# A change to a kernel

A Trainium2 kernel in raw Bass. Each change is traced through the code before it is run; then its result is given, and at the end why.

## The inputs

From the reference program:

~~~python
kernel_name = 'mk_macaron_d1_jaxref_r8_326379'
_drawn_inputs = setup_inputs
def setup_inputs(seed: int=0):
    np.random.seed(seed)
    _w = jnp.asarray
    def _L0_attn_setup():
        import jax, jax.numpy as jnp
        import numpy as np
        H = 16
        G = 4
        MAX_POS = 128
        key = jax.random.key(seed)
        ks = jax.random.split(key, 6)
        B, T, D = (8, 128, 128)
        hd = D // H
        s = 0.02
        return {'x': jax.random.normal(ks[0], (B, T, D), jnp.float32), 'Wq': jax.random.normal(ks[1], (D, D), jnp.float32) * s, 'Wk': jax.random.normal(ks[2], (hd * G, D), jnp.float32) * s, 'Wv': jax.random.normal(ks[3], (hd * G, D), jnp.float32) * s, 'Wo': jax.random.normal(ks[4], (D, D), jnp.float32) * s, 'E': jax.random.normal(ks[5], (2 * MAX_POS - 1, hd), jnp.float32) * s}
    _L0_attn_in = _L0_attn_setup()
    def _L0_ffn_setup():
        import jax, jax.numpy as jnp
        import numpy as np
        D_MODEL = 128
        M = 64
        INNER = 16
        key = jax.random.key(seed)
        ks = jax.random.split(key, 9)
        def init(k, shape, fan_in):
            bound = 1.0 / np.sqrt(fan_in)
            return jax.random.uniform(k, shape, jnp.float32, -bound, bound)
        x = jax.random.normal(ks[0], (16, 512, D_MODEL), dtype=jnp.float32)
        Win = init(ks[1], (D_MODEL, M), D_MODEL)
        bin_ = init(ks[2], (M,), D_MODEL)
        W1 = init(ks[3], (M, INNER), 1)
        b1 = init(ks[4], (M, INNER), 1)
        W2 = init(ks[5], (M, INNER), INNER)
        b2 = init(ks[6], (M,), INNER)
        Wout = init(ks[7], (M, D_MODEL), M)
        bout = init(ks[8], (D_MODEL,), M)
        return {'x': x, 'Win': Win, 'bin_': bin_, 'W1': W1, 'b1': b1, 'W2': W2, 'b2': b2, 'Wout': Wout, 'bout': bout}
    _L0_ffn_in = _L0_ffn_setup()
    _d = {'L0_attn_x': _L0_attn_in['x'], 'L0_attn_Wq': _L0_attn_in['Wq'], 'L0_attn_Wk': _L0_attn_in['Wk'], 'L0_attn_Wv': _L0_attn_in['Wv'], 'L0_attn_Wo': _L0_attn_in['Wo'], 'L0_attn_E': _L0_attn_in['E'], 'L0_ffn_Win': _L0_ffn_in['Win'], 'L0_ffn_bin_': _L0_ffn_in['bin_'], 'L0_ffn_W1': _L0_ffn_in['W1'], 'L0_ffn_b1': _L0_ffn_in['b1'], 'L0_ffn_W2': _L0_ffn_in['W2'], 'L0_ffn_b2': _L0_ffn_in['b2'], 'L0_ffn_Wout': _L0_ffn_in['Wout'], 'L0_ffn_bout': _L0_ffn_in['bout']}
    _x0 = _d['L0_attn_x']
    _d['L0_attn_x'] = jax.random.normal(jax.random.fold_in(jax.random.key(seed), 1), (2, 1024, 128), dtype=_x0.dtype)
    del _x0
    return _d
def setup_inputs(seed=0):
    import zlib
    import numpy as np
    out = dict(_drawn_inputs(seed))
    spreads = {}
    factors = {'L0_attn_Wq': 8.0,
     'L0_attn_Wk': 8.0,
     'L0_attn_Wv': 8.0,
     'L0_attn_Wo': 8.0,
     'L0_attn_E': 8.0,
     'L0_ffn_bin_': 8.0}
    for name, (base, spread) in spreads.items():
        noise = np.random.default_rng([zlib.crc32(name.encode()), seed]).standard_normal(out[name].shape)
        drawn = base * np.exp(spread * noise) if base else spread * noise
        out[name] = jnp.asarray(drawn.astype(out[name].dtype))
    for name, factor in factors.items():
        out[name] = (out[name] * factor).astype(out[name].dtype)
    return out
~~~

## The kernel

This version passes the check below. Parts that the changes do not touch are left out, as marked.

~~~python
from contextlib import ExitStack
import concourse.bass as bass
from concourse import mybir
F32 = mybir.dt.float32
BF16 = mybir.dt.bfloat16
ALU = mybir.AluOpType
ACT = mybir.ActivationFunctionType
AX_X = mybir.AxisListType.X
P = 128
B, T, D = 2, 1024, 128
H, G, HD = 16, 4, 8
REACH = 127
NE = 2 * REACH + 1
M, INNER = 64, 16
EPS = 1e-5
NT = B * T // P
QT = T // P
UNITS = B * H // 2
BANK = 512
NEAR = 3 * P
QEW = 256
SLOT = P + T * QEW + P
SETS = 3
QSETS = 5
KSETS = 2
QE_SLOTS = 4
HB = 64
Q_PART = (0, 0, 0, 1, 1, 2)
# ... lines 29 to 35 stand in the diff
ACT_ORDER = ((0, 9, 1, 2, 10, 3, 4, 11, 5, 6, 12, 7, 8),
             (0, 10, 1, 2, 11, 3, 4, 12, 5, 6, 13, 7, 8, 9),
# ... lines 38 to 47 left out
S_LEAD = 11
Q_LEAD = 26
M_LEAD = 3
Q_FIRST = 16
SLOTS = UNITS * QT
AT_SLOT = SLOTS - Q_LEAD
NORM_SLOT = SLOTS - S_LEAD - 1
XNT_SLOT = NORM_SLOT + 2
S_SLOT = XNT_SLOT + 1
RELU_SLOT = S_SLOT + 2
RELUS = (2, 2, 2, 2, 1, 1)
# ... lines 59 to 65 stand in the diff
    t_at, s_at, user = {}, {}, {}
    def t_entry(key, banks):
        i = len(t_at)
        bank = banks[turn[0] % len(banks)]
        turn[0] += 1
        t_at[key] = (i, bank, user.get(bank))
        user[bank] = ("t", i)
    def s_entry(key, bank):
        t = s_at[key] = (len(s_at), bank, user.get(bank))
        user[bank] = ("s", t[0])
    turn, s_turn = [0], [0]
    def s_next(key):
        s_entry(key, S_BANKS[s_turn[0] % 3])
        s_turn[0] += 1
# ... lines 80 to 86 stand in the diff
            t_entry(("at", n - AT_SLOT), banks)
        for t in range(4):
            if 0 <= n < SLOTS:
                t_entry(("exp", n, t), banks)
            if t == 3:
                if (n + M_LEAD) % QT == 0 and 0 <= n + M_LEAD < SLOTS:
                    s_next(("max", (n + M_LEAD) // QT))
                if n % QT == 1 and n > QT:
                    if n < XNT_SLOT:
# ... lines 96 to 133 left out
    quarter = j // 2
    return quarter, quarter % 2, 4 * (quarter // 2) + 2 * (j % 2)
def macaron_attention(nc, x, w_rows, w_channels, E_t, e_masks, k_shift, b_out, out):
    with ExitStack() as ctx:
        def sb(name, shape, dt):
# ... lines 139 to 146 stand in the diff
        x1 = sb("x1", [P, NT, D], F32)
        attn = sb("attn", [P, QT, B * D], F32)
# ... lines 149 to 155 stand in the diff
        w2_c = w_chan[:, 1 + 2 * INNER:1 + 3 * INNER]
        b2_c, wout = w_chan[:, 1 + 3 * INNER:2 + 3 * INNER], w_chan[:, 2 + 3 * INNER:]
        kshift = sb("kshift", [2 * G * HD, 1], F32)
        bout = sb("bout", [P, D], F32)
        minus_half = sb("minus_half", [P, NT], F32)
        zeros = sb("zeros", [2 * QE_SLOTS, P], F32)
        e_mask = sb("e_mask", [P, 3], F32)
        e_rows = sb("e_rows", [P, QEW], BF16)
        bias = sb("bias", [P, SETS, 2, QT, BANK], F32)
        q_set = sb("q_set", [P, QSETS, 2, T], BF16)
        k_set = sb("k_set", [P, KSETS, 2, T], BF16)
# ... lines 167 to 182 left out
        def part(i, cols, dt=F32):
            words = cols if dt == F32 else cols // 2
            v = room[i][:, used[i]:used[i] + words]
            used[i] += words
            assert used[i] <= 2 * QT * BANK
            return v if dt == F32 else v.bitcast(dt)
        def tiles(i, cols=QT * D):
            return part(i, cols).rearrange("p (t d) -> p t d", d=D)
        def parts3(i):
            return part(i, 3 * T, BF16).rearrange("p (s t) -> p s t", s=3)
        xn, xn_t, x_biased = [tiles(1), tiles(2)], [part(1, T), part(2, T)], [tiles(1), tiles(2)]
        x_in = [tiles(0), tiles(2)]
        hidden = qe_stage[:, 0].rearrange("p t w -> p (t w)").rearrange("p (j t) -> p j t", j=4)
# ... lines 196 to 206 stand in the diff
        e_rel, e_rest = e_room[:, 0:QEW], e_room[:, QEW:2 * QEW]
        e_part = e_room[:, 2 * QEW:4 * QEW].bitcast(BF16)[:, 0:3 * QEW].rearrange("p (s w) -> p s w", s=3)
        q32 = [v.rearrange("p t d -> p (t d)") for v in xn]
        q_rest = [v.rearrange("p t d -> p (t d)") for v in x_in]
        k32 = [v.rearrange("p t d -> p (t d)")[0:2 * G * HD, :] for v in x_biased]
        k_rest = [v[0:2 * G * HD, :] for v in xn_t]
        x_loaded = [sem(f"x_loaded{c}") for c in range(2)]
        rows_loaded = sem("rows_loaded")
# ... lines 215 to 224 stand in the diff
        e_ready = sem("e_ready")
        pads_written = sem("pads_written")
# ... lines 227 to 229 left out
        rstd_ready = sem("rstd_ready")
        xn_ready = sem("xn_ready")
# ... lines 232 to 248 left out
        q_scaled = sem("q_scaled")
        k_shifted = sem("k_shifted")
        q_split_step = sem("q_split_step")
        k_split_step = sem("k_split_step")
        q_cut_by_act = sem("q_cut_by_act")
        q_rest_by_pool = sem("q_rest_by_pool")
        k_cut_by_act = sem("k_cut_by_act")
        k_rest_by_pool = sem("k_rest_by_pool")
        v_cleared = sem("v_cleared")
        v_ready = sem("v_ready")
        q_stored = sem("q_stored")
        k_stored = sem("k_stored")
        q_loaded = [sem(f"q_loaded{s}") for s in range(QSETS)]
        k_loaded = [sem(f"k_loaded{s}") for s in range(KSETS)]
# ... lines 263 to 283 left out
        x2_ready = sem("x2_ready")
# ... lines 285 to 296 stand in the diff
            return sum(len(order) for order in DVE_ORDER[:r])
# ... lines 298 to 300 left out
        def wait_bank(eng, entry):
            before = entry[2]
            if before is not None:
                eng.wait_ge(t_freed if before[0] == "t" else s_freed, before[1] + 1)
        @block.sync
# ... lines 306 to 350 stand in the diff
                for q in (h, h + 2):
                    wait(sp, bias_loaded[q], 16 * (u - QE_SLOTS + 1))
                z = 2 * (u % QE_SLOTS) + h
                dst = qe_dram[z, P:P + T * QEW].rearrange("(t p w) -> p t w", p=P, w=QEW)[:, 4 * half:4 * half + 4]
                sp.dma_start(dst, qe_stage[:, h, 4 * half:4 * half + 4, :]).then_inc(qe_stored[quarter], 16)
            def load_skewed(u, quarter):
                h, half = quarter % 2, quarter // 2
                for q in (h, h + 2):
                    sp.wait_ge(qe_stored[q], 16 * u + 16)
                if u >= SETS:
                    sp.wait_ge(t_filled, T_DONE[u - SETS])
                z = 2 * (u % QE_SLOTS) + h
                src = bass.AP(qe_dram.tensor, z * SLOT + P - 1 + 4 * half * P * QEW, [[QEW - 1, P], [P * QEW, 4], [1, NEAR]])
                sp.dma_start(bias[:, u % SETS, h, 4 * half:4 * half + 4, 0:NEAR], src).then_inc(bias_loaded[quarter], 16)
            def max_rows(u):
                sp.wait_ge(max_step, 3 * u + 3)
                for base in (0, HB):
# ... lines 368 to 403 stand in the diff
            for v in range(UNITS):
                if 1 <= v and v + 2 < UNITS:
                    for quarter in range(4):
                        load_skewed(v + 2, quarter)
                if v % 2 == 0 and 4 <= v + 2 < UNITS:
                    load_k((v + 2) // 2)
                if v + 4 < UNITS:
                    load_q(v + 4)
# ... lines 412 to 418 left out
            for c in range(4):
                sp.wait_ge(x_new, 4 + c + 1)
                sp.dma_start(out_dram[:, 4 * c:4 * c + 4, :], xn[c // 2][:, 4 * (c % 2):4 * (c % 2) + 4, :]).then_inc(out_stored, 16)
            sp.wait_ge(out_stored, 64)
        @block.gpsimd
        def _(pool):
            pool.memset(ident[:], 0.0).then_inc(ident_zero, 1)
            pool.wait_ge(ident_zero, 1)
            pool.affine_select(out=ident[:], in_=ident[:], compare_op=ALU.not_equal, fill=1.0, base=0,
# ... lines 428 to 434 stand in the diff
                    pool.wait_ge(var_ready, 2 * r + c + 1)
                    pool.tensor_tensor(rstd[:, cols], var_eps[:, cols], minus_half[:, cols], ALU.pow
                                       ).then_inc(rstd_ready, 1)
# ... lines 438 to 457 stand in the diff
                h, half = quarter % 2, quarter // 2
# ... lines 459 to 463 left out
            def fix(u, quarter):
                h, half = quarter % 2, quarter // 2
                rows = bias[:, u % SETS, h, 4 * half:4 * half + 4, :]
# ... lines 467 to 476 left out
                pool.tensor_tensor(right, right, kept.broadcast_to([P, right.shape[1], P]), ALU.subtract
                                   ).then_inc(bias_fixing, 1)
                pool.wait_ge(bias_fixing, 3 * number + 3)
                pool.affine_select(out=right, in_=right, compare_op=ALU.is_ge, fill=0.0, base=-1,
                                   pattern=[[0, right.shape[1]], [-1, P]], channel_multiplier=1).then_inc(bias_ready, 1)
            def clear_rest(i):
                pool.memset(bias[:, i, :, :, NEAR:BANK], 0.0).then_inc(rest_cleared, 1)
# ... lines 484 to 499 stand in the diff
            for quarter in range(4):
# ... lines 501 to 515 stand in the diff
            for v in range(UNITS):
                ahead = 1 <= v and v + 2 < UNITS
                for quarter in range(4):
                    if v + 3 < UNITS:
# ... lines 520 to 525 left out
            pool.wait_ge(t_filled, T_DONE[UNITS - 3])
# ... lines 527 to 529 left out
            pool.wait_ge(t_filled, T_DONE[UNITS - 2])
            x_biased_of(1, x1[:, QT:2 * QT, :])
        @block.scalar
        def _(act):
# ... lines 534 to 543 left out
            def relus(r, order):
                if order:
                    act.wait_ge(s_by_act, r + 1)
                    if r == 2:
                        for quarter in range(4):
                            act.wait_ge(qe_stored[quarter], 16 * UNITS)
                        act.wait_ge(q_last_ready, 4 * UNITS)
                for j in order:
                    if j < PE_UNITS[r]:
# ... lines 553 to 555 left out
                        dst, done = hidden[:, n % 4, :], h_by_act
                    else:
                        room_no = j - PE_UNITS[r]
                        if r:
                            act.wait_ge(g_step, dve_units_before(r - 1)
                                        + DVE_ORDER[r - 1].index(PE_UNITS[r - 1] + room_no) + 1)
# ... lines 562 to 582 stand in the diff
            relus(0, ACT_ORDER[0])
            xn_t_copy(1)
            s_copy(1)
# ... lines 586 to 592 stand in the diff
                u = j // QT
                quarter, h, qt = qe_tile(j % QT)
                act.wait_ge(t_filled, number + 1)
                wait(act, qe_stored[quarter], 16 * u)
                wait(act, q_last_ready, 4 * (u - 1) + quarter + 1)
                act.copy(qe_stage[:, h, qt:qt + 2, :].rearrange("p t w -> p (t w)"), ps[:, from_bank, :]).then_inc(t_freed, 1)
            def exponents(n, t):
# ... lines 600 to 603 left out
                act.activation(probs[:, 4 * (n % 2) + t, :], ps[:, from_bank, :], ACT.Exp).then_inc(t_freed, 1)
            def copy_out(u):
# ... lines 606 to 608 left out
                act.copy(o_raw[:], ps[:, OUT_BANK, :]).then_inc(o_copied, 1)
            def attention_rows(c):
                number, from_bank, _ = T_AT["at", c]
                act.wait_ge(t_filled, number + 1)
                dst = at_t[:, c * BANK:(c + 1) * BANK].rearrange("p (t e q) -> p e t q", t=4, e=2)
                act.copy(dst, ps[:, from_bank, :].rearrange("p (e t q) -> p e t q", e=2, t=4)).then_inc(t_freed, 1)
            def slot(n):
                if Q_FIRST <= n + Q_LEAD < SLOTS:
# ... lines 617 to 622 stand in the diff
                    if t == 2:
# ... lines 624 to 627 left out
                if n == XNT_SLOT:
# ... lines 629 to 648 stand in the diff
            dst = at_t[:, 0:BANK].rearrange("p (t e q) -> p e t q", t=4, e=2)
            act.copy(dst, ps[:, 0, :].rearrange("p (e t q) -> p e t q", e=2, t=4)).then_inc(at_by_act, 1)
            xn_t_copy(5)
            s_copy(3)
# ... lines 653 to 660 stand in the diff
                    if f == 0 and c == 0:
                        dve.wait_ge(x_loaded[b], 16)
# ... lines 663 to 667 left out
                    for t in range(4 * c, 4 * c + 4):
                        dve.bn_stats(stats[:, QT * b + t, :], src[:, t, :]).then_inc(stats_ready, 1)
                statistics(0)
                for c in range(2):
                    if c == 0:
                        statistics(1)
                    for t in range(4 * c, 4 * c + 4):
                        dve.wait_ge(stats_ready, QT * r + t + 1)
                        dve.bn_aggr(mean_var[:, QT * b + t, :], stats[:, QT * b + t, :]).then_inc(mean_ready, 1)
# ... lines 677 to 722 left out
            def residual(r, dst):
                b = r % B
                dve.wait_ge(x_biased_ready, r + 1)
                for c in range(2):
                    dve.wait_ge(y_in_psum, 2 * r + c + 1)
                    dve.scalar_tensor_tensor(out=flat(dst[:, 4 * c:4 * c + 4, :]), in0=ps[:, FFN_OUT[r][c], :], scalar=0.5,
                                             in1=flat(x_biased[b][:, 4 * c:4 * c + 4, :]),
                                             op0=ALU.mult, op1=ALU.add).then_inc(x_new, 1)
            def split(parts, value, rest, step):
                dve.tensor_copy(parts[0][:, 0, :], value[0]).then_inc(step, 1)
                dve.wait_ge(step, 1)
                dve.tensor_tensor(rest[0], value[0], parts[0][:, 0, :], ALU.subtract).then_inc(step, 1)
# ... lines 735 to 749 stand in the diff
            layer_norm(1, x_in[1])
# ... lines 751 to 757 left out
            dve.wait_ge(q_scaled, 2)
            split(q_split, q32, q_rest, q_split_step)
            dve.wait_ge(e_loaded, 48)
            dve.tensor_copy(e_rev[:, NE:QEW], e_rev[:, NE - 1:NE]).then_inc(e_step, 1)
            dve.wait_ge(e_step, 1)
            dve.tensor_scalar(e_rel, e_rev, e_rev[:, 0:1], None, ALU.subtract).then_inc(e_step, 1)
# ... lines 764 to 770 left out
            dve.tensor_tensor(e_part[:, 2, :], e_rest, e_part[:, 1, :], ALU.subtract).then_inc(e_step, 1)
            dve.wait_ge(e_step, 6)
            dve.tensor_scalar(e_rows[:], e_part[:, 0, :], e_mask[:, 0:1], None, ALU.mult).then_inc(e_ready, 1)
            for i in (1, 2):
                dve.wait_ge(e_ready, i)
                dve.scalar_tensor_tensor(out=e_rows[:], in0=e_part[:, i, :], scalar=e_mask[:, i:i + 1], in1=e_rows[:],
                                         op0=ALU.mult, op1=ALU.add).then_inc(e_ready, 1)
            hidden_sum(1)
            g_total(1)
            place_v(0)
            dve.wait_ge(k_shifted, 2)
            split(k_split, k32, k_rest, k_split_step)
# ... lines 783 to 789 stand in the diff
                h, qt, _ = score_tile(sc, t)
# ... lines 791 to 799 left out
                else:
                    dve.tensor_reduce(far_max[:, par, tile:tile + 1], ps[:, from_bank, :], AX_X, ALU.max).then_inc(s_freed, 1)
# ... lines 802 to 805 left out
            def max_parts(u):
                number, from_bank, _ = S_AT["max", u]
                rows = ps[0:2 * QT, from_bank, 0:P]
# ... lines 809 to 818 left out
            def normalise(u):
# ... lines 820 to 828 left out
                for h in range(2):
                    cols = D * b + HD * (2 * (u % QT) + h)
                    dst = attn[:].rearrange("p (t c) d -> p c t d", c=2)[:, :, :, cols:cols + HD]
                    dve.tensor_tensor(dst, o[:, h, :, :, 0:HD], r[:, h].broadcast_to([P, 2, 4, HD]),
                                      ALU.mult).then_inc((attn_ready, s_freed)[h], 1)
            def add_attention(b, c, from_bank, done):
                cols = flat(x1_of[b][:, 4 * c:4 * c + 4, :])
                dve.tensor_tensor(cols, ps[:, from_bank, :], cols, ALU.add).then_inc(done, 1)
            def slot(n):
                for t in range(4):
# ... lines 839 to 847 left out
                    if 0 <= n + S_LEAD < SLOTS:
# ... lines 849 to 854 stand in the diff
                if n == XNT_SLOT:
# ... lines 856 to 860 left out
            for n in range(-S_LEAD, SLOTS + 2):
                slot(n)
            dve.wait_ge(at_in_psum, 2)
            dst = at_t[:, BANK:T].rearrange("p (t e q) -> p e t q", t=4, e=2)
            dve.tensor_copy(dst, ps[:, 1, :].rearrange("p (e t q) -> p e t q", e=2, t=4)).then_inc(at_by_dve, 1)
# ... lines 866 to 875 left out
        def _(pe):
            def transposes(r):
                b = r % B
                for c in range(2):
                    for t in range(4 * c, 4 * c + 4):
                        pe.wait_ge(xn_ready, QT * r + t + 1)
                        last = pe.transpose(ps[:, NORM_BANKS[r][c], P * (t % 4):P * (t % 4) + P], xn[b][:, t, :], ident[:])
# ... lines 883 to 887 left out
            def bottleneck(r):
                b = r % B
                copied(r if r < B else r + B)
                for h in range(2):
                    last = pe.matmul(ps[M * h:M * h + M, FFN_S[r], :], win, xn_t[b][:, h * BANK:(h + 1) * BANK],
                                     start=True, stop=True)
                last.then_inc(s_in_psum, 1)
            def hidden_sum(r, units):
                for j in units:
# ... lines 897 to 899 left out
                    pe.matmul(ps[:, FFN_HIDDEN[r], :], w2_diag[:, j, :], hidden[:, n % 4, :],
                              start=(j == 0), stop=(j == PE_UNITS[r] - 1)).then_inc(h_used, 1)
            def widen(r):
                b = r % B
                pe.wait_ge(g_ready, r + 1)
                for t in range(QT):
                    rows = slice(M * (t // 4), M * (t // 4) + M)
                    last = pe.matmul(ps[:, FFN_OUT[r][t // 4], P * (t % 4):P * (t % 4) + P],
# ... lines 908 to 924 stand in the diff
            transposes(0)
            pe.wait_ge(rows_loaded, 16)
# ... lines 927 to 930 left out
            pe.wait_ge(channels_loaded, 16)
# ... lines 932 to 938 stand in the diff
                u, s, g = j // QT, j // QT % QSETS, j % 2
                quarter, h, qt = qe_tile(j % QT)
                rows = slice(HB * g, HB * g + KS)
                if j % QT == 0:
                    pe.wait_ge(q_loaded[s], 16 * Q_LOADS * (u // QSETS + 1))
                wait_bank(pe, entry)
                for i in range(2):
                    last = pe.matmul(ps[:, entry[1], QEW * i:QEW * i + QEW], q_set[rows, s, h, P * (qt + i):P * (qt + i) + P],
                                     e_rows[rows, :], start=True, stop=True)
                last.then_inc(t_filled, 1)
            def scores(sc, t, g):
# ... lines 950 to 953 left out
                rows = slice(HB * g, HB * g + KS)
# ... lines 955 to 1038 left out
            def slot(n):
# ... lines 1040 to 1051 left out
                for t in range(4):
                    if t == 3:
# ... lines 1054 to 1059 left out
                        if n in (AT_SLOT + 2, AT_SLOT + 3):
                            c = n - AT_SLOT - 2
                            pe.wait_ge(t_freed, T_AT["at", c][0] + 1)
                            entry = S_AT["proj", c]
# ... lines 1064 to 1069 stand in the diff
                if n == S_SLOT:
                    bottleneck(2)
# ... lines 1072 to 1074 left out
            pe.wait_ge(q_scaled, 2)
            pe.wait_ge(k_shifted, 2)
            pe.wait_ge(e_ready, 3)
# ... lines 1078 to 1092 stand in the diff
            pe.wait_ge(s_freed, S_AT["out", UNITS - 1][0] + 1)
            for c in range(2):
# ... lines 1095 to 1103 left out
def kernel(L0_attn_x, L0_attn_Wq, L0_attn_Wk, L0_attn_Wv, L0_attn_Wo, L0_attn_E, L0_ffn_Win, L0_ffn_bin_,
# ... lines 1105 to 1109 left out
    E = np.asarray(L0_attn_E)
    win, wq, wk, wv, wo = (np.asarray(L0_ffn_Win), np.asarray(L0_attn_Wq).T, np.asarray(L0_attn_Wk).T,
# ... lines 1112 to 1115 left out
    for base in (0, HB):
# ... lines 1117 to 1124 left out
        "k_shift": np.concatenate([np.tile(E[NE - 1], G), np.tile(E[0], G)])[:, None],
# ... lines 1126 to 1137 left out
~~~

## The check

Each version is built for the chip and then run in the instruction-level simulator with its race detector on. The run must end, and the outputs must be finite and agree with the reference within bounds. A version can fail by a data race, a semaphore race, a deadlock, NaN or inf, wrong values, a read of memory that it has not written, or a refusal by the build. The simulator fills memory that was never written with NaN and refuses most reads of bytes that still belong to an earlier tile.

## Change 1, to the kernel above

~~~diff
--- before.py
+++ after.py
@@ -29,7 +29,6 @@
 K_PART = (0, 1, 2, 0, 1, 0)
 KS = HD * len(Q_PART)
 KM = KS + 3
-QD = 3 * HD
 PE_UNITS = (9, 10, 6, 9)
 ACT_UNITS = 4
 OWN_UNITS = tuple(INNER - n - ACT_UNITS for n in PE_UNITS)
@@ -59,7 +58,7 @@
 SUM_SLOT = RELU_SLOT + len(RELUS)
 assert sum(RELUS) == len(ACT_ORDER[2]) and SUM_SLOT < SLOTS
 OUT_BANK = 1
-T_EARLY, T_BANKS, T_LATE = (0, 1, 3), (0, 2, 3, 4), (0, 2, 3)
+T_EARLY, T_BANKS, T_LATE = (0, 3), (0, 2, 3, 4), (0, 2, 3)
 S_BANKS = (5, 6, 7)
 LATE_BANK = 4
 def rings():
@@ -80,7 +79,7 @@
     for j in range(Q_FIRST):
         t_entry(("qe", j), T_EARLY)
     for n in range(-S_LEAD, SLOTS + 2):
-        banks = T_BANKS if n < XNT_SLOT else T_LATE
+        banks = T_EARLY if n < 0 else T_BANKS if n < XNT_SLOT else T_LATE
         if Q_FIRST <= n + Q_LEAD < SLOTS:
             t_entry(("qe", n + Q_LEAD), banks)
         if n in (AT_SLOT, AT_SLOT + 1):
@@ -139,8 +138,8 @@
             return ctx.enter_context(nc.sbuf_tensor(name, shape, dt))
         def sem(name):
             return ctx.enter_context(nc.semaphore(name))
-        q_parts = nc.dram_tensor("q_parts", [2 * UNITS, QD, T], BF16, kind="Internal").ap()
-        k_parts = nc.dram_tensor("k_parts", [B, 2 * G, 3 * HD, T], BF16, kind="Internal").ap()
+        q_rows = nc.dram_tensor("q_rows", [KS, UNITS, 2 * T], BF16, kind="Internal").ap()
+        k_rows = nc.dram_tensor("k_rows", [KM, B, 2, G, T], BF16, kind="Internal").ap()
         qe_dram = nc.dram_tensor("qe_dram", [QE_SLOTS * 2, SLOT], F32, kind="Internal").ap()
         ps = ctx.enter_context(nc.psum_tensor("ps", [P, 8, BANK], F32))
         ident = sb("ident", [P, P], F32)
@@ -149,7 +148,9 @@
         v_all = sb("v_all", [P, B, G, QT, 32], F32)
         w_row = sb("w_row", [P, M + D + 3 * G * HD + D], F32)
         at_q, at_k, at_v, at_o = M, M + D, M + D + 2 * G * HD, M + D + 3 * G * HD
-        win, wq, wk = w_row[:, 0:M], w_row[:, at_q:at_k], w_row[:, at_k:at_v]
+        win = w_row[:, 0:M]
+        w_sorted = sb("w_sorted", [P, D + 2 * G * HD], F32)
+        wq, wk = w_sorted[:, 0:D], w_sorted[:, D:]
         wv, wo = w_row[:, at_v:at_o], w_row[:, at_o:at_o + D]
         w_chan = sb("w_chan", [P, 3 * INNER + 2 + D], F32)
         bin_c, w1_c, b1_c = w_chan[:, 0:1], w_chan[:, 1:1 + INNER], w_chan[:, 1 + INNER:1 + 2 * INNER]
@@ -196,11 +197,12 @@
         hidden_dve = part(1, ACT_UNITS * BANK).rearrange("p (j t) -> p j t", j=ACT_UNITS)
         hidden_own, h_pre = part(1, BANK), part(1, BANK)
         s_t, g_sum, g_t = [[part(1, BANK), late_rows[:, BANK * i:BANK * i + BANK]] for i in range(3)]
-        stats = part(1, NT * 6).rearrange("p (t s) -> p t s", t=NT)
-        mean_var = part(1, NT * 2).rearrange("p (t s) -> p t s", t=NT)
-        var_eps = part(1, NT)
-        rstd = part(1, NT)
+        norms = sb("norms", [P, 10 * NT], F32)
+        stats = norms[:, 0:6 * NT].rearrange("p (t s) -> p t s", t=NT)
+        mean_var = norms[:, 6 * NT:8 * NT].rearrange("p (t s) -> p t s", t=NT)
+        var_eps, rstd = norms[:, 8 * NT:9 * NT], norms[:, 9 * NT:]
         e_rev = part(2, QEW)
+        ones = part(0, 2 * BANK, BF16)[0:3 * QT * B, :]
         q_split = [parts3(0), parts3(2)]
         k_split = [v[0:2 * G * HD] for v in (parts3(0), parts3(2))]
         e_room = q_split[1].rearrange("p s t -> p (s t)").bitcast(F32)
@@ -215,10 +217,10 @@
         channels_loaded = sem("channels_loaded")
         e_loaded = sem("e_loaded")
         bout_loaded = sem("bout_loaded")
+        w_sorted_ready = sem("w_sorted_ready")
         ident_zero = sem("ident_zero")
         ident_ready = sem("ident_ready")
         consts_ready = sem("consts_ready")
-        k_ones = sem("k_ones")
         diag_ready = sem("diag_ready")
         bout_halved = sem("bout_halved")
         e_step = sem("e_step")
@@ -285,12 +287,12 @@
         out_stored = sem("out_stored")
         x_dram = x.rearrange("(t p) d -> p t d", p=P)
         out_dram = out.rearrange("(t p) d -> p t d", p=P)
-        Q_LOADS, K_LOADS = 12, 6
+        Q_LOADS, K_LOADS = 2, 2
+        PARTS_STORED = 16 * len(Q_PART)
         def qe_done(j):
             return T_AT["qe", j][0] + 1
-        def bank(b, i):
-            return 4 * b + i
-        NORM_BANKS = ((0, 1), (4, 5), (0, 1), (4, 5), (5, 6), (0, 1))
+        NORM_BANKS = ((0, 1), (4, 5), (0, 1), (1, 2), (5, 6), (0, 1))
+        Q_BANKS, K_BANKS, V_BANK = ((2, 3), (4, 1)), ((0, 1), (2, 4)), (2, 1)
         FFN_S, FFN_HIDDEN = (2, 6, 7, 2), (3, 7, 5, 3)
         FFN_OUT = ((0, 1), (4, 5), (6, 7), (0, 1))
         def dve_units_before(r):
@@ -306,45 +308,34 @@
         def _(sp):
             for c in range(2):
                 sp.dma_start(x_in[c], x_dram[:, 8 * c:8 * c + 8, :]).then_inc(x_loaded[c], 16)
-            sp.wait_ge(consts_ready, 2)
+            sp.wait_ge(consts_ready, 3)
             sp.dma_start(qe_dram[:, 0:P], zeros[:]).then_inc(pads_written, 16)
             sp.dma_start(qe_dram[:, SLOT - P:SLOT], zeros[:]).then_inc(pads_written, 16)
-            def store_q(b):
-                for i in range(3):
-                    if b == 0:
-                        sp.wait_ge(q_split_step, 2 * i + 1)
-                    else:
-                        sp.wait_ge(q_cut_by_act, i + 1)
-                    dst = q_parts[b * H:(b + 1) * H, HD * i:HD * i + HD, :]
-                    sp.dma_start(dst, q_split[b][:, i, :]).then_inc(q_stored, 16)
-            def store_k(b):
-                for i in range(3):
-                    if b == 0:
-                        sp.wait_ge(k_split_step, 2 * i + 1)
-                    else:
-                        sp.wait_ge(k_cut_by_act, i + 1)
-                    dst = k_parts[b, :, HD * i:HD * i + HD, :]
-                    sp.dma_start(dst, k_split[b][:, i, :]).then_inc(k_stored, 16)
+            sp.dma_start(k_rows[KS:KM].rearrange("r b v g t -> (r b v g) t"), ones).then_inc(pads_written, 16)
+            def store_q(b, i):
+                for r in range(len(Q_PART)):
+                    if Q_PART[r] == i:
+                        dst = q_rows[HD * r:HD * r + HD, QT * b:QT * b + QT, :].rearrange("d u (h t) -> d (u h) t", h=2)
+                        sp.dma_start(dst, q_split[b][:, i, :]).then_inc(q_stored, 16)
+            def store_k(b, i):
+                for r in range(len(K_PART)):
+                    if K_PART[r] == i:
+                        dst = k_rows[HD * r:HD * r + HD, b].rearrange("d v g t -> d (v g) t")
+                        sp.dma_start(dst, k_split[b][:, i, :]).then_inc(k_stored, 16)
             def load_q(u):
                 if u >= QSETS:
                     sp.wait_ge(t_filled, T_DONE[u - QSETS])
                 s = u % QSETS
                 for base in (0, HB):
-                    for h in range(2):
-                        for i, r in enumerate((0, 3, 5)):
-                            times, rows = Q_PART.count(i), base + HD * r
-                            src = q_parts[2 * u + h, HD * i:HD * i + HD, :].rearrange("(o d) t -> o d t", o=1)
-                            sp.dma_start(q_set[rows:rows + times * HD, s, h, :], src.broadcast_to([times, HD, T])
-                                         ).then_inc(q_loaded[s], 16)
+                    sp.dma_start(q_set[base:base + KS, s, :, :].rearrange("p h t -> p (h t)"), q_rows[:, u, :]
+                                 ).then_inc(q_loaded[s], 16)
             def load_k(group):
                 if group >= KSETS:
                     sp.wait_ge(t_filled, T_DONE[2 * (group - KSETS) + 1])
                 s = group % KSETS
                 for base in (0, HB):
-                    for r, n in ((0, 3), (3, 2), (5, 1)):
-                        src = k_parts[group // G].rearrange("(v g) r t -> g r v t", g=G)[group % G, 0:HD * n]
-                        rows = base + HD * r
-                        sp.dma_start(k_set[rows:rows + HD * n, s, :, :], src).then_inc(k_loaded[s], 16)
+                    sp.dma_start(k_set[base:base + KM, s, :, :], k_rows[:, group // G, :, group % G, :]
+                                 ).then_inc(k_loaded[s], 16)
             def store_qe(u, quarter):
                 h, half = quarter % 2, quarter // 2
                 sp.wait_ge(t_freed, qe_done(QT * u + 2 * quarter + 1))
@@ -368,36 +359,43 @@
                     for i in range(3):
                         row = base + KS + i
                         sp.dma_start(q_set[row:row + 1, u % QSETS, :, :], neg_part[:, i, :]).then_inc(max_rows_placed, 16)
-            store_q(0)
-            sp.wait_ge(q_stored, 48)
-            sp.wait_ge(k_ones, 2)
+            for i in range(3):
+                sp.wait_ge(q_split_step, (1, 3, 4)[i])
+                store_q(0, i)
+            sp.wait_ge(q_stored, PARTS_STORED)
             load_q(0)
             load_q(1)
-            store_k(0)
-            for quarter in range(4):
+            for quarter in range(2):
                 store_qe(0, quarter)
-            sp.wait_ge(pads_written, 32)
-            sp.wait_ge(k_stored, 48)
+            for i in range(3):
+                sp.wait_ge(k_split_step, (1, 3, 4)[i])
+                store_k(0, i)
+            for quarter in range(2, 4):
+                store_qe(0, quarter)
+            sp.wait_ge(pads_written, 48)
+            sp.wait_ge(k_stored, PARTS_STORED)
             load_k(0)
             for quarter in range(4):
                 load_skewed(0, quarter)
             load_q(2)
-            load_q(3)
             for quarter in range(4):
                 store_qe(1, quarter)
             sp.wait_ge(g_ready, 2)
             sp.wait_ge(v_in_psum, 1)
-            sp.wait_ge(k_split_step, 5)
             for quarter in range(4):
                 load_skewed(1, quarter)
-            max_rows(0)
-            store_q(1)
-            store_k(1)
+            load_q(3)
             load_k(1)
             for quarter in range(4):
                 store_qe(2, quarter)
-            sp.wait_ge(q_stored, 96)
-            sp.wait_ge(k_stored, 96)
+            max_rows(0)
+            for i in range(3):
+                sp.wait_ge(*((q_cut_by_act, i + 1) if i < 2 else (q_rest_by_pool, 2)))
+                store_q(1, i)
+                sp.wait_ge(*((k_cut_by_act, i + 1) if i < 2 else (k_rest_by_pool, 2)))
+                store_k(1, i)
+            sp.wait_ge(q_stored, 2 * PARTS_STORED)
+            sp.wait_ge(k_stored, 2 * PARTS_STORED)
             sp.wait_ge(v_in_psum, 2)
             for quarter in range(4):
                 load_skewed(2, quarter)
@@ -428,7 +426,11 @@
                                pattern=[[-1, P]], channel_multiplier=1).then_inc(ident_ready, 1)
             pool.memset(minus_half[:], -0.5).then_inc(consts_ready, 1)
             pool.memset(zeros[:], 0.0).then_inc(consts_ready, 1)
-            pool.wait_ge(consts_ready, 2)
+            pool.memset(ones, 1.0).then_inc(consts_ready, 1)
+            pool.wait_ge(consts_ready, 3)
+            pool.memset(v_all[:], 0.0).then_inc(v_cleared, 1)
+            pool.wait_ge(v_cleared, 1)
+            pool.memset(v_all[:, :, :, :, HD:HD + 1], 1.0).then_inc(v_cleared, 1)
             def rstd_of(r):
                 for c in range(2):
                     cols = slice(QT * (r % B) + 4 * c, QT * (r % B) + 4 * c + 4)
@@ -438,20 +440,22 @@
             def x_biased_of(b, src):
                 bout_all = bout[:].rearrange("p (o d) -> p o d", o=1).broadcast_to([P, QT, D])
                 pool.tensor_tensor(x_biased[b], src, bout_all, ALU.add).then_inc(x_biased_ready, 1)
+            pool.wait_ge(bout_loaded, 16)
+            pool.tensor_scalar(bout[:], bout[:], 0.5, None, ALU.mult).then_inc(bout_halved, 1)
+            pool.wait_ge(bout_halved, 1)
+            pool.wait_ge(rows_loaded, 16)
+            for dst, a, b in ((wq, at_q, at_k), (wk, at_k, at_v)):
+                pool.tensor_copy(dst.rearrange("p (d h) -> p d h", d=HD), w_row[:, a:b].rearrange("p (h d) -> p d h", d=HD)
+                                 ).then_inc(w_sorted_ready, 1)
+            for b in range(B):
+                pool.wait_ge(x_loaded[b], 16)
+                x_biased_of(b, x_in[b])
             rstd_of(0)
             rstd_of(1)
             pool.wait_ge(channels_loaded, 16)
             pool.wait_ge(ident_ready, 1)
             for j in range(max(PE_UNITS)):
                 pool.tensor_scalar(w2_diag[:, j, :], ident[:], w2_c[:, j:j + 1], None, ALU.mult).then_inc(diag_ready, 1)
-            pool.wait_ge(bout_loaded, 16)
-            pool.tensor_scalar(bout[:], bout[:], 0.5, None, ALU.mult).then_inc(bout_halved, 1)
-            pool.wait_ge(bout_halved, 1)
-            for b in range(B):
-                x_biased_of(b, x_in[b])
-            pool.memset(v_all[:], 0.0).then_inc(v_cleared, 1)
-            pool.wait_ge(v_cleared, 1)
-            pool.memset(v_all[:, :, :, :, HD:HD + 1], 1.0).then_inc(v_cleared, 1)
             rstd_of(2)
             rstd_of(3)
             def keep_last(u, quarter):
@@ -484,16 +488,19 @@
                 pool.wait_ge(rest_cleared, i + 1)
             def rests_of_parts():
                 pool.wait_ge(v_in_psum, B)
-                for i in range(2):
-                    for parts, value, rest, cut, rest_made in ((q_split, q32, q_rest, q_cut_by_act, q_rest_by_pool),
-                                                               (k_split, k32, k_rest, k_cut_by_act, k_rest_by_pool)):
-                        dst, src = ((rest, value), (value, rest))[i]
-                        pool.wait_ge(cut, i + 1)
-                        pool.tensor_tensor(dst[1], src[1], parts[1][:, i, :], ALU.subtract).then_inc(rest_made, 1)
+                for parts, value, rest, cut, rest_made in ((q_split, q32, q_rest, q_cut_by_act, q_rest_by_pool),
+                                                           (k_split, k32, k_rest, k_cut_by_act, k_rest_by_pool)):
+                    pool.wait_ge(cut, 1)
+                    pool.tensor_tensor(rest[1], value[1], parts[1][:, 0, :], ALU.subtract).then_inc(rest_made, 1)
+            def last_parts():
+                for parts, rest, cut, rest_made in ((q_split, q_rest, q_cut_by_act, q_rest_by_pool),
+                                                    (k_split, k_rest, k_cut_by_act, k_rest_by_pool)):
+                    pool.wait_ge(cut, 2)
+                    pool.tensor_tensor(parts[1][:, 2, :], rest[1], parts[1][:, 1, :], ALU.subtract).then_inc(rest_made, 1)
             for quarter in range(4):
                 keep_last(0, quarter)
-            pool.wait_ge(q_stored, 48)
-            pool.wait_ge(k_stored, 48)
+            pool.wait_ge(q_stored, PARTS_STORED)
+            pool.wait_ge(k_stored, PARTS_STORED)
             clear_rest(0)
             for quarter in range(4):
                 fix(0, quarter)
@@ -501,15 +508,16 @@
                 keep_last(1, quarter)
             pool.wait_ge(g_ready, 2)
             pool.wait_ge(v_in_psum, 1)
-            pool.wait_ge(k_split_step, 5)
+            pool.wait_ge(k_split_step, 4)
             clear_rest(1)
             for quarter in range(4):
                 fix(1, quarter)
             rests_of_parts()
             for quarter in range(4):
                 keep_last(2, quarter)
-            pool.wait_ge(q_stored, 96)
-            pool.wait_ge(k_stored, 96)
+            last_parts()
+            pool.wait_ge(q_stored, 2 * PARTS_STORED)
+            pool.wait_ge(k_stored, 2 * PARTS_STORED)
             clear_rest(2)
             for quarter in range(4):
                 fix(2, quarter)
@@ -562,21 +570,30 @@
                         dst, done = hidden_dve[:, room_no, :], h_for_dve
                     act.activation(dst, s_t[r % B], ACT.Relu, bias=b1_c[:, j:j + 1],
                                    scale=w1_c[:, j:j + 1]).then_inc(done, 1)
-            def projected(b):
+            def scale_q(b):
                 for c in range(2):
                     act.wait_ge(q_in_psum, 2 * b + c + 1)
-                    act.mul(q32[b][:, c * BANK:(c + 1) * BANK], ps[:, bank(b, 2 + c), :], (1.0 / HD) ** 0.5
+                    act.mul(q32[b][:, c * BANK:(c + 1) * BANK], ps[:, Q_BANKS[b][c], :], (1.0 / HD) ** 0.5
                             ).then_inc(q_scaled, 1)
+            def shift_k(b):
                 for c in range(2):
                     act.wait_ge(k_in_psum, 2 * b + c + 1)
-                    act.activation(k32[b][:, c * BANK:(c + 1) * BANK], ps[0:2 * G * HD, bank(b, c), :], ACT.Identity,
+                    act.activation(k32[b][:, c * BANK:(c + 1) * BANK], ps[0:2 * G * HD, K_BANKS[b][c], :], ACT.Identity,
                                    bias=kshift[:, 0:1]).then_inc(k_shifted, 1)
+            def cut(i):
+                for parts, value, rest, done, rest_made in ((q_split, q32, q_rest, q_cut_by_act, q_rest_by_pool),
+                                                            (k_split, k32, k_rest, k_cut_by_act, k_rest_by_pool)):
+                    if i:
+                        act.wait_ge(rest_made, i)
+                    else:
+                        act.wait_ge(*((q_scaled, 4) if parts is q_split else (k_shifted, 4)))
+                    act.copy(parts[1][:, i, :], (value, rest)[i][1]).then_inc(done, 1)
             act.dma_start(w_row[:], w_rows).then_inc(rows_loaded, 16)
             act.dma_start(w_chan[:], w_channels).then_inc(channels_loaded, 16)
             act.dma_start(bout[:], b_out.partition_broadcast(P)).then_inc(bout_loaded, 16)
             act.dma_start(e_rev[:, 0:NE], E_t).then_inc(e_loaded, 16)
             act.dma_start(e_mask[:], e_masks).then_inc(e_loaded, 16)
-            act.dma_start(kshift[:], k_shift).then_inc(e_loaded, 16)
+            act.dma_start(kshift[:], k_shift.rearrange("(h d) o -> d h o", d=HD), allow_slow_non_contiguous=True).then_inc(e_loaded, 16)
             xn_t_copy(0)
             act.wait_ge(channels_loaded, 16)
             s_copy(0)
@@ -586,7 +603,8 @@
             relus(1, ACT_ORDER[1][:ACT_FIRST])
             xn_t_copy(2)
             act.wait_ge(e_loaded, 48)
-            projected(0)
+            scale_q(0)
+            shift_k(0)
             relus(1, ACT_ORDER[1][ACT_FIRST:])
             def stage_qe(j):
                 number, from_bank, _ = T_AT["qe", j]
@@ -617,6 +635,13 @@
                     stage_qe(n + Q_LEAD)
                 if n in (AT_SLOT, AT_SLOT + 1):
                     attention_rows(n - AT_SLOT)
+                if n == -S_LEAD + 2:
+                    scale_q(1)
+                if n == -S_LEAD + 3:
+                    shift_k(1)
+                    cut(0)
+                if n == -2:
+                    cut(1)
                 if n == S_SLOT + 1:
                     s_copy(2)
                 for t in range(4):
@@ -629,20 +654,9 @@
                     xn_t_copy(4)
                 if n >= QT and n % QT == 0:
                     copy_out(n // QT - 1)
-            for j in range(12):
+            for j in range(Q_FIRST):
                 stage_qe(j)
             xn_t_copy(3)
-            projected(1)
-            for j in range(12, Q_FIRST):
-                stage_qe(j)
-            act.wait_ge(q_scaled, 4)
-            act.wait_ge(k_shifted, 4)
-            for i in range(3):
-                for parts, value, rest, cut, rest_made in ((q_split, q32, q_rest, q_cut_by_act, q_rest_by_pool),
-                                                           (k_split, k32, k_rest, k_cut_by_act, k_rest_by_pool)):
-                    if i:
-                        act.wait_ge(rest_made, i)
-                    act.copy(parts[1][:, i, :], (value, rest, value)[i][1]).then_inc(cut, 1)
             for n in range(-S_LEAD, SLOTS + 1):
                 slot(n)
             act.wait_ge(at_in_psum, 1)
@@ -653,8 +667,6 @@
             relus(3, ACT_ORDER[3])
         @block.vector
         def _(dve):
-            for base in (32, HB + 32):
-                dve.memset(k_set[base:base + 32, :, :, :], 1.0).then_inc(k_ones, 1)
             def layer_norm(r, src):
                 f, b = r // B, r % B
                 def statistics(c):
@@ -735,15 +747,13 @@
                 dve.wait_ge(step, 2)
                 dve.tensor_copy(parts[0][:, 1, :], rest[0]).then_inc(step, 1)
                 dve.wait_ge(step, 3)
-                dve.tensor_tensor(value[0], rest[0], parts[0][:, 1, :], ALU.subtract).then_inc(step, 1)
-                dve.wait_ge(step, 4)
-                dve.tensor_copy(parts[0][:, 2, :], value[0]).then_inc(step, 1)
+                dve.tensor_tensor(parts[0][:, 2, :], rest[0], parts[0][:, 1, :], ALU.subtract).then_inc(step, 1)
             def place_v(b):
                 dve.wait_ge(v_in_psum, b + 1)
                 dve.wait_ge(v_cleared, 2)
                 for t in range(QT):
                     dve.tensor_copy(v_all[:, b, :, t, 0:HD],
-                                    ps[:, bank(b, 2), 32 * t:32 * t + 32].rearrange("p (g d) -> p g d", g=G)
+                                    ps[:, V_BANK[b], 32 * t:32 * t + 32].rearrange("p (g d) -> p g d", g=G)
                                     ).then_inc(v_ready, 1)
             x1_of = [x1[:, QT * b:QT * b + QT, :] for b in range(B)]
             layer_norm(0, x_in[0])
@@ -783,7 +793,6 @@
             residual(1, x1_of[1])
             layer_norm(3, x1_of[1])
             xn_t_copy(3)
-            place_v(1)
             def score_max(sc, t):
                 number, from_bank, _ = S_AT["score", sc, t]
                 u, s, par = sc // QT, sc // QT % SETS, sc // QT % 2
@@ -849,6 +858,8 @@
                         score_max(n + S_LEAD, t)
                 if (n + S_LEAD) % QT == QT - 1 and n + S_LEAD < SLOTS:
                     unit_max((n + S_LEAD) // QT)
+                if n == -S_LEAD + 4:
+                    place_v(1)
                 if n == NORM_SLOT:
                     dve.wait_ge(t_filled, T_DONE[UNITS - 3])
                     layer_norm(4, x1_of[0])
@@ -908,17 +919,22 @@
                                      g_t[b][rows, P * (t % 4):P * (t % 4) + P], wout[rows, :], start=True, stop=True)
                     if t % 4 == 3:
                         last.then_inc(y_in_psum, 1)
-            def project(b):
+            def project_q(b):
+                pe.wait_ge(w_sorted_ready, 2)
                 copied(B + b)
                 for c in range(2):
-                    pe.matmul(ps[:, bank(b, 2 + c), :], wq, xn_t[b][:, c * BANK:(c + 1) * BANK],
+                    pe.matmul(ps[:, Q_BANKS[b][c], :], wq, xn_t[b][:, c * BANK:(c + 1) * BANK],
                               start=True, stop=True).then_inc(q_in_psum, 1)
+            def project_k(b):
                 for c in range(2):
-                    pe.matmul(ps[0:2 * G * HD, bank(b, c), :], wk, xn_t[b][:, c * BANK:(c + 1) * BANK],
+                    if K_BANKS[b][c] in Q_BANKS[b]:
+                        pe.wait_ge(q_scaled, 2 * b + Q_BANKS[b].index(K_BANKS[b][c]) + 1)
+                    pe.matmul(ps[0:2 * G * HD, K_BANKS[b][c], :], wk, xn_t[b][:, c * BANK:(c + 1) * BANK],
                               start=True, stop=True).then_inc(k_in_psum, 1)
-                pe.wait_ge(q_scaled, 2 * b + 1)
+            def project_v(b):
+                pe.wait_ge(q_scaled, 2 * b + Q_BANKS[b].index(V_BANK[b]) + 1)
                 for t in range(QT):
-                    last = pe.matmul(ps[:, bank(b, 2), 32 * t:32 * t + 32], xn_t[b][:, P * t:P * t + P], wv,
+                    last = pe.matmul(ps[:, V_BANK[b], 32 * t:32 * t + 32], xn_t[b][:, P * t:P * t + P], wv,
                                      start=True, stop=True)
                 last.then_inc(v_in_psum, 1)
             pe.wait_ge(ident_ready, 1)
@@ -932,7 +948,9 @@
             widen(0)
             hidden_sum(1, range(PE_FIRST))
             transposes(2)
-            project(0)
+            project_q(0)
+            project_k(0)
+            project_v(0)
             hidden_sum(1, range(PE_FIRST, PE_UNITS[1]))
             def qe(j):
                 entry = T_AT["qe", j]
@@ -1064,6 +1082,16 @@
                             wait_bank(pe, entry)
                             project_out(c, entry[1], s_filled)
                     together(n, t)
+                if n == -S_LEAD + 1:
+                    project_q(1)
+                if n == -S_LEAD + 2:
+                    project_k(1)
+                if n == -S_LEAD + 3:
+                    project_v(1)
+                if n == -1:
+                    pe.wait_ge(q_scaled, 4)
+                    pe.wait_ge(k_shifted, 4)
+                    pe.wait_ge(v_ready, NT)
                 if n == XNT_SLOT:
                     pe.wait_ge(s_freed, S_AT["max", UNITS - 1][0] + 1)
                     transposes(4)
@@ -1078,15 +1106,10 @@
             for j in range(8):
                 qe(j)
             widen(1)
-            for j in range(8, 12):
+            for j in range(8, Q_FIRST):
                 qe(j)
+            pe.wait_ge(v_ready, QT)
             transposes(3)
-            project(1)
-            pe.wait_ge(q_scaled, 4)
-            pe.wait_ge(k_shifted, 4)
-            pe.wait_ge(v_ready, NT)
-            for j in range(12, Q_FIRST):
-                qe(j)
             for n in range(-S_LEAD, SLOTS + 2):
                 slot(n)
             pe.wait_ge(attn_ready, UNITS)
~~~

### Trace

1. Hunks in order:
 - `QD` removed.
 - `T_EARLY` becomes (0, 3) and is used for all n < 0.
 - `q_rows`/`k_rows` replace `q_parts`/`k_parts` in DRAM.
 - `w_sorted` is added, and `wq`, `wk` now view it.
 - `norms` is a new tensor; stats leave room 1.
 - `ones` takes part of room 0.
 - `w_sorted_ready` is added, `k_ones` removed.
 - `Q_LOADS, K_LOADS = 2, 2`, and `PARTS_STORED` = 96.
 - New `NORM_BANKS[3]`, `Q_BANKS`, `K_BANKS`, `V_BANK`.
 - SP stores, loads and start order are rewritten.
 - Pool: `ones` memset, early v_all, sorted weights, `last_parts`, new wait counts.
 - Act: `scale_q`, `shift_k`, `cut`, moved into slots -9, -8 and -2.
 - DVE: split has four steps; `place_v(1)` moves to slot -7.
 - PE: `project_q/k/v(1)` in slots -10, -9, -8; waits at n == -1.

2. Does the permuted layout stay consistent? `wq` column h*8+d moves to d*16+h, so q rows are ordered (d, head). `store_q` writes `q_rows[8r:8r+8, 8b:8b+8]` viewed as [8, 16, 1024], from 128 rows in order (d, head). Head 2u+h is index (u h), and `load_q` takes 48 rows of `q_rows[:, u, :]`, which is [48, 2048], into `q_set[base:base+48]`. For K, row d*8+(v g) goes to `k_rows[.., b]` as d (v g) t, and group G selects g = group%4. `kshift` is loaded as "(h d) o -> d h o", matching the new row order. The copies match.

3. Semaphore counts. Q_PART has 3, 2 and 1 repeats: six stores of 16 give 96. Both passes total 192, equal to `2 * PARTS_STORED`. Each set load has two DMAs, 32, matching the printed `16 * Q_LOADS * (u // QSETS + 1)`. The split steps are cut 1, rest 2, cut 3, last 4; SP waits (1, 3, 4). Pool waits k_split_step 4, the new final value. These close.

4. PSUM in the first phase. `project_q(0)` uses 2, 3; K uses 0, 1; V uses 2 after q_scaled 1. PE then waits q_scaled 2 and k_shifted 2 before qe on banks 0 and 3. `transposes(3)` writes 1 and 2: bank 1 is released by k_shifted 2, and bank 2 by `pe.wait_ge(v_ready, QT)`. `project_q(1)` writes 4 and 1: bank 4 held FFN_OUT[1][0], read by residual(1), which precedes layer_norm(3) and its xn_ready; bank 1 passes through `copied(B + b)`. `project_k(1)` uses 2, then 4 after q_scaled 3. `project_v(1)` uses 1 after q_scaled 4. Banks 2 and 4 join the ring at n = 0; at n == -1 PE waits q_scaled 4, k_shifted 4 and v_ready 16. No bank conflict remains.

5. Does the new interleaving deadlock? Act at slot -9 does stage_qe(17), then scale_q(1), fed by PE slot -10. At slot -8, shift_k(1) is fed by PE slot -9 and cut(0) follows. Pool's `rests_of_parts` needs v_in_psum 2 from PE slot -8 and cut 1; then `keep_last(2)`, then `last_parts` with cut 2 from act slot -2. Act slot -2 first stages qe(24), needing q set 3 (loaded earlier) and `q_last_ready` 9, which `keep_last(2, 0)` precedes. SP's `max_rows(0)` needs max_step 3, whose PE "max" entry is at n = -3, before the PE wait at -1. No cycle appears.

6. Room 2 reuse. `k_rest[1]` is xn_t[1]; Pool overwrites it after v_in_psum 2, when PE has finished reading it. `q32[1]` is xn[1], written after transposes(3). `q_split[1]` overlays e_room, whose last use is e_ready 3, awaited by PE before these projections. Parts written by `last_parts` are stored only after q_rest_by_pool 2 and k_rest_by_pool 2. Ordered.

7. Room 0 and the new `ones`. After x_in[0] (words 0 to 1023), `part(0, 2 * BANK, BF16)` takes words 1024 to 1535, partitions 0 to 47. Pool writes it and raises consts_ready; SP waits 3 and issues `sp.dma_start(k_rows[KS:KM]..., ones).then_inc(pads_written, 16)`. The shape is 3·2·2·4 = 48 rows by 1024, so the transfer fits. SP waits pads_written 48 before load_k(0) and load_skewed(0): those are ordered.

8. Is there another writer of those bytes? The set-size bound 2*QT*BANK and the waits on stored parts before `clear_rest(i)` and `load_skewed(i)` indicate that room i lies over bias set i, though the line defining room is left out. `clear_rest(0)` is `pool.memset(bias[:, i, :, :, NEAR:BANK], 0.0)`. In set 0, tile 2 of h = 0 covers words 1024 to 1535; its columns 384 to 511 are words 1408 to 1535, the last quarter of `ones`. So the memset overwrites bytes which the DMA reads.

9. What orders them? Before `clear_rest(0)` Pool waits `q_stored` 96 and `k_stored` 96, and runs keep_last(0). No Pool line shown waits pads_written. keep_last's inner lines are left out; stage_qe waits q_last_ready before reusing qe_stage, so keep_last reads qe_stage and has no apparent need of the pads. SP's own pads wait comes after all K stores have been issued, so k_stored reaching 96 does not imply that SP has passed it.

10. Could SP queue order supply the edge? The Trainium skill's DMA page says completion is not FIFO per issuing engine, and that different DMAs use different subsets of the 16 engines. The ones DMA has 48 rows, divisible by 16, hence 16 engines; the K stores' outer dims are 8 and 64, hence 8. Completion of a K store on its eight engines says, by itself, nothing about the other eight engines reading `ones`. The kernel itself waits separately on `qe_stored[h]` and `qe_stored[h + 2]` for DMAs of one queue, in keeping with that. The read of `ones` and Pool's memset therefore stay unordered.

11. Other places. bout halving and x_loaded are each awaited on Pool, x_biased on DVE; v_all's memset precedes place_v through v_cleared 2; w_sorted is awaited by PE before project_q. SBUF growth is 768 + 640 bytes; the full total cannot be formed.

12. Weighing: values, banks and progress hold on the printed lines. The open place is `ones` in room 0, read by an SP DMA counted on pads_written and overwritten by Pool's `clear_rest(0)`, which waits only the other two store semaphores. In time the DMA probably finishes long before, so values would survive, but the detector should find an unordered write after read. The forecast is a data race, with doubt about whether the detector credits queue order.

Verdict before the run: it fails with a data race (chance of passing: 36 in 100).

### Result

The version passed the check. It also gave the right result on a Trainium2 chip.

## Why change 1 passed

A near version failed with a data race:

~~~text
RaceCondition: Single-core race (core 0)
WRITE(bias) without proper synchronization with prior op READ(bias) which is DVE instruction #153, but this WRITE is only synchronized with DVE instructions through #152. The current op is SDMA packets on HWDGE queue of SP (qSPDynamicHW) engines 0,1,2,3,4,5,6,7,8,9,10,11,12,13,14,15 (#40 on engine 0).
[cut]
~~~

From that version to this one:

~~~diff
--- before.py
+++ after.py
@@ -198,8 +198,8 @@
         hidden_own, h_pre = part(1, BANK), part(1, BANK)
         s_t, g_sum, g_t = [[part(1, BANK), late_rows[:, BANK * i:BANK * i + BANK]] for i in range(3)]
-        stats = part(1, NT * 6).rearrange("p (t s) -> p t s", t=NT)
-        mean_var = part(1, NT * 2).rearrange("p (t s) -> p t s", t=NT)
-        var_eps = part(1, NT)
-        rstd = part(1, NT)
+        norms = sb("norms", [P, 10 * NT], F32)
+        stats = norms[:, 0:6 * NT].rearrange("p (t s) -> p t s", t=NT)
+        mean_var = norms[:, 6 * NT:8 * NT].rearrange("p (t s) -> p t s", t=NT)
+        var_eps, rstd = norms[:, 8 * NT:9 * NT], norms[:, 9 * NT:]
         e_rev = part(2, QEW)
         ones = part(0, 2 * BANK, BF16)[0:3 * QT * B, :]
@@ -493,4 +493,5 @@
                     pool.wait_ge(cut, 1)
                     pool.tensor_tensor(rest[1], value[1], parts[1][:, 0, :], ALU.subtract).then_inc(rest_made, 1)
+            def last_parts():
                 for parts, rest, cut, rest_made in ((q_split, q_rest, q_cut_by_act, q_rest_by_pool),
                                                     (k_split, k_rest, k_cut_by_act, k_rest_by_pool)):
@@ -515,4 +516,5 @@
             for quarter in range(4):
                 keep_last(2, quarter)
+            last_parts()
             pool.wait_ge(q_stored, 2 * PARTS_STORED)
             pool.wait_ge(k_stored, 2 * PARTS_STORED)
~~~

The deciding edit is on PE: all `Q_FIRST` = 16 `qe(j)` now precede `transposes(3)`. In the kernel before the change `qe(12)` to `qe(15)` followed it. `load_skewed(1, 3)` waits `qe_stored[3]`, whose store needs `qe_done(15)`; that chain put `layer_norm(3)`, awaited through `xn_ready`, before the load. The chain is now gone.

With `stats` in room 1 this is fatal. The parts before it take 3·1024 + 2048 + 2·512 + 3·512 = 7680 words, so `stats` starts exactly at tile 15 of set 1, and quarter 3 writes columns 0 to 383 of that tile. SP's other waits (`g_ready` 2, `v_in_psum` 1) do not cover `layer_norm(3)`. A path through Pool covers only its first part: `stage_qe` of unit 1 waits `q_last_ready`, which follows Pool's `rstd_of(3)` and so its wait for `var_ready`, but the reads of the mean and `rstd` that come after the variances stay unordered. The `norms` tensor removes the shared bytes.

The message fits: counted from zero, SP's DMA 40 is the fourth of `load_skewed(1)`. DVE #152 would then be the last variance step, and #153 is likely the first read of the mean and `rstd` after it; the message does not name the line. The rule, that a DMA write must be ordered after an earlier read of its bytes, comes from the message.

The other hunks matter too: without separate `last_parts`, Pool would wait for cut 2 before `keep_last(2)`, while act's `stage_qe(24)` waits `q_last_ready` 9 before `cut(1)`. That deadlock is not run.

The trace in hindsight. No step asked why `norms = sb("norms", [P, 10 * NT], F32)` left room 1. Step 1 listed it and step 11 counted only its 640 bytes. Step 4 followed PSUM through the moved `transposes(3)`, but not the SBUF order lost with it; adding up room 1 and following `qe_done(15)` would have shown the risk and its cure. Step 5 did close the other risk correctly, with `keep_last(2)` before `last_parts`.

Steps 9 and 10 missed an order, and step 10's conclusion is false. The overlap of `ones` (words 1408 to 1535) with `clear_rest(0)` follows from the printed sizes if room 0 is set 0, and 8 engines for the K stores follows from the DMA page's rule for the printed shapes. But both steps looked only at the store semaphores and the pads. `load_q(0)` follows `ones` on the same queue with 48 rows on both sides, hence 16 engines; PE's `qe(0)` waits its `q_loaded`, `stage_qe(0)` waits that matmul, and Pool's `keep_last(0)`, before `clear_rest(0)`, works on the staged rows. The DMA page says that, within one queue of one engine, a later descriptor's completion means that earlier ones have finished reading. That supports order on every shared engine. The run reported no race there; that this path is the edge which counted is inferred, since the waits inside `keep_last` are left out and no message names it.

To carry over. When a change moves producers ahead of a step whose completion they used to imply, list the scratch buffers that this step still reads and check that each later DMA into those bytes has another ordering wait, or that the scratch has moved to its own tensor.
